# A change to a kernel

A Trainium2 kernel in raw Bass. Each change is traced through the code before it is run; then its result is given, and at the end why.

## The inputs

From the reference program:

~~~python
kernel_name = 'mk_prb_d1_jaxref_r8_c63ea5'
~~~

The reference program's inputs, by name, type and shape:

~~~text
L0_attn_x: float32 [4, 1024, 128]
L0_attn_W_attn: float32 [128, 384]
L0_attn_b_attn: float32 [384]
L0_attn_W_proj: float32 [128, 128]
L0_attn_b_proj: float32 [128]
L0_attn_score_gain: float32 []
L0_ffn_gate_w: float32 [128, 8]
L0_ffn_gate_b: float32 [8]
L0_ffn_w1: float32 [8, 128, 256]
L0_ffn_b1: float32 [8, 256]
L0_ffn_w2: float32 [8, 128, 256]
L0_ffn_b2: float32 [8, 256]
L0_ffn_wg: float32 [8, 256, 256]
L0_ffn_bg: float32 [8, 256]
L0_ffn_w3: float32 [8, 256, 128]
L0_ffn_b3: float32 [8, 128]
~~~

## The kernel

This version passes the check below. Parts that the changes do not touch are left out, as marked.

~~~python
from contextlib import ExitStack
import concourse.bass as bass
from concourse import mybir
F32 = mybir.dt.float32
BF16 = mybir.dt.bfloat16
I32 = mybir.dt.int32
ALU = mybir.AluOpType
ACT = mybir.ActivationFunctionType
AX = mybir.AxisListType.X
P = 128
LN_EPS = 1e-5
SMALL = 1e-6
HUGE = 1e30
TINY = 1e-37
HALF = 512
TERMS = ((0, 3, 0), (3, 5, 1), (5, 6, 2))
NK = 6
VW = 10
SUM_R, SUM_U = 8, 9
def wait(engine, semaphore, value):
    if isinstance(value, int) and value <= 0:
        return
    engine.wait_ge(semaphore, value)
def layer_kernel(nc, x, w_attn, b_attn, w_proj, b_proj, score_gain, gate_w, gate_b,
                 w1, b1, w2, b2, wg, bg, w3, b3, out):
    B, T, C = x.shape
    E, _, F = w1.shape
    H = 16
    D = C // H
    N = B * T
    NT = N // P
    TB = T // P
    assert C == P and D == 8 and F == 2 * P
    TOPK = 2
    NX = -(-(N * TOPK + E * (P - 1)) // P)
    NX += -NX % 4
    XW = C + 2
    NQ = B * H // 4
    CH = T // HALF
    STEPS = [(c, j) for c in range(CH) for j in range(TB) if P * j < HALF * (c + 1)]
    NS = len(STEPS)
    NH = 2 * NS
    LOW = [max(0, P * j - HALF * c) for c, j in STEPS]
    DIAG = [P * j >= HALF * c for c, j in STEPS]
    ND = 2 * sum(DIAG)
    masks_to = lambda y: y // NH * ND + sum(DIAG[z // 2] for z in range(y % NH + 1))
    PIECES, MCOLS = [], TB - 1
# ... lines 48 to 63 left out
    NP = len(PIECES)
    ENDS = [max(k for k in range(NS) if STEPS[k][0] == c) for c in range(CH)]
    LAST = [2 * max(k for k in range(NS) if STEPS[k][0] == c) + 1 for c in range(CH)]
    PLAN = ["V", "VA", "V", "VA", "V", "VA", "VA", "VA", "", "V", "", "", "V", "", "", "",
            "V", "VA", "V", "VA", "V", "VA", "VA", "VA"]
    PIECE_OF = [(h, e) for h in range(NH) for e in PLAN[h]]
    assert len(PIECE_OF) == NP
    R_POOL = {1, 3, 5, 7, 8, 10, 12, 14, 17, 19, 21, 23}
    RLAG, AVLAG = 2, 5
    NU, NW = 8, 8
    NSLOT, NPB = 5, 2
    QUAD_SLOTS = -(-4 * NS // NSLOT) * NSLOT
    slot_of = lambda n: n % (4 * NS) % NSLOT
    def slot_free(n):
        q, k = divmod(n, 4 * NS)
        v = q * QUAD_SLOTS + k - NSLOT
        return v // QUAD_SLOTS * 4 * NS + min(v % QUAD_SLOTS + 1, 4 * NS)
    def pieces_done(m, engine):
        q, k = divmod(m, NP)
        return q * sum(e == engine for _, e in PIECE_OF) + sum(e == engine for _, e in PIECE_OF[:k + 1])
    MID = NQ // 2 - 1
    def by_pool(i, y):
        if isinstance(i, int) and i == 0 and y < POOL_FROM:
            return False
        return y % NH in R_POOL
    POOL_FROM = 2 * NH - 8
    ROUTE_M, ROUTE_PLACES, ROUTE_STEPS = 13, 30, 33
    ctx = ExitStack()
    with ctx:
        def sb(name, shape, dt=F32):
            return ctx.enter_context(nc.sbuf_tensor(name, shape, dt))
        def sem(name):
            return ctx.enter_context(nc.semaphore(name))
        def dram(name, shape, dt=F32):
            return nc.dram_tensor(name, shape, dt, kind="Internal").ap()
        qk_d = dram("qk_stacked", [2, B * P, NK, T], BF16)
        v_d = dram("v_stationary", [NQ, P, TB, 4 * VW])
        y_d = dram("attention_of_v", [B * H, D, T])
        s_d = dram("sums_of_r_and_u", [2, CH, B * H, HALF])
        xs_d = dram("sorted_x", [NX * P, XW])
        ys_d = dram("weighted_y", [N * TOPK + 2 * P, C])
        ident = sb("ident", [P, P])
        tri = sb("earlier", [P, P])
        ones = sb("ones", [P, P])
# ... lines 108 to 122 left out
        gsign = sb("gsign", [P, 4])
        xn_row = sb("xn_row", [P, NT, XW])
        xn = xn_row[:, :, 0:C]
        empty = sb("empty", [P, 2, XW])
        row_info = sb("row_info", [P, NX, 2])
        row_to = [sb(f"row_to{i}", [P, 1], I32) for i in range(2)]
        logit = sb("logit", [P, NT, E])
        prob = sb("prob", [P, NT, 2])
        pos = sb("pos", [P, 2, NT], I32)
        te = sb("te", [P, NX + 4], I32)
        gate_v, gate_p = sb("gate_v", [P, 1]), sb("gate_p", [P, NX])
        msum = sb("msum", [P, NQ, 4, MCOLS])
        weights = ExitStack()
        w12, wgs, w3s, b12, bgs, b3s = [weights.enter_context(nc.sbuf_tensor(name, shape, F32)) for name, shape in (
# ... lines 137 to 140 left out
        x_t, xnT_all = [weights.enter_context(nc.sbuf_tensor(name, shape, F32)) for name, shape in (
            ("x_t", [P, NT, C]), ("xnT_all", [P, B, T]))]
        qkf = x_t[:, :, :].rearrange("p n c -> p (n c)").rearrange("p (a s t) -> p a s t", a=2, s=2)
        xnb = [weights.enter_context(nc.sbuf_tensor(f"xnb{i}", [P, TB, C], F32)) for i in range(2)]
        xnT = [weights.enter_context(nc.sbuf_tensor(f"xnT{i}", [P, T], F32)) for i in range(2)]
        vb = [weights.enter_context(nc.sbuf_tensor(f"vb{i}", [P, 4, TB, 4, VW], F32)) for i in range(2)]
        rest = weights.enter_context(nc.sbuf_tensor("rest", [P, 2, T], F32))
        weights.close()
        gat = sb("gat", [P, 2, NT, C])
        sb("rest_of_weights", [P, E * (7 * F + 3 * C) - 2 * NT * C])
        xt = [sb(f"xt{i}", [P, XW]) for i in range(2)]
        bank = [ctx.enter_context(nc.psum_tensor(f"bank{i}", [P, 2, HALF], F32)) for i in range(4)]
        c_pool, c_vec = sem("constants_pool"), sem("constants_vec")
        w_in, w_ffn = sem("small_weights_in"), sem("ffn_weights_in")
# ... lines 155 to 166 left out
        z_out, row_end, xs_out = sem("xs_emptied"), sem("row_ends"), sem("xs_scattered")
# ... lines 168 to 171 left out
        acc_ev = sem("acc_evacuated")
        y_out, s_out = [sem("y_stored0"), sem("y_stored1")], [sem("sums_stored0"), sem("sums_stored1")]
        p_ready, p_used = sem("piece_ready"), {"V": sem("piece_used_vec"), "A": sem("piece_used_act")}
        fx = [sem("ffn_x_in0"), sem("ffn_x_in1")]
        fy = [sem("ffn_y_out0"), sem("ffn_y_out1")]
        f = {n: sem("ffn_" + n) for n in
             ("tx", "cx", "mx", "bx", "z", "tz", "cz", "mg", "bg", "sl", "ts", "cs", "my", "by", "wy")}
        rows_in = sem("row_info_in")
# ... lines 180 to 183 left out
        NG, NG_POOL = 4, 1
# ... lines 185 to 188 left out
        def tmp(name, shape, dt=F32):
            return phase.enter_context(nc.sbuf_tensor(name, shape, dt))
# ... lines 191 to 203 left out
        phase.enter_context(nc.sbuf_tensor("before_parts", [P, (NU + NW) * 2 * HALF - (B - 1) * 3 * T], F32))
        parts = tmp("parts", [P, B, 2, 3, T], BF16)
        phase.close()
        U = [tmp(f"U{i}", [P, 2, HALF]) for i in range(NU)]
        W = [tmp(f"W{i}", [P, 2, HALF]) for i in range(NW)]
        yq = [tmp(f"yq{i}", [P, CH, HALF]) for i in range(2)]
        tmp("rest_of_parts", [P, 3 * T - 2 * CH * HALF])
        junk = [tmp(f"junk{i}", [P, HALF], BF16) for i in range(NPB)]
        QS = [tmp(f"QS{i}", [P, 2, T], BF16) for i in range(2)]
        KS = [tmp(f"KS{i}", [P, 4, T], BF16) for i in range(2)]
        VS = [tmp(f"VS{i}", [P, TB, 4, VW]) for i in range(2)]
        phase.close()
        tmp("before_experts", [P, (NU + NW // 2) * 2 * HALF])
        xT = [tmp(f"xT{i}", [P, C]) for i in range(2)]
        xb = [tmp(f"xb{i}", [P, 2 * F]) for i in range(2)]
        zb = [tmp(f"zb{i}", [P, F]) for i in range(2)]
        zT = [tmp(f"zT{i}", [P, 2, P]) for i in range(2)]
        gb = [tmp(f"gb{i}", [P, F]) for i in range(2)]
        sg = [tmp(f"sg{i}", [P, F]) for i in range(2)]
        sT = [tmp(f"sT{i}", [P, 2, P]) for i in range(2)]
        yb = [tmp(f"yb{i}", [P, C]) for i in range(2)]
        phase.close()
        mrow = tmp("mrow", [P, TB // CH, CH * B * H])
        sums = tmp("sums", [P, 2, HALF])
# ... lines 228 to 237 left out
        def rows_of(ap, n):
            return ap.to_broadcast([P, n])
        score = lambda n: bank[slot_of(n) // 2][:, slot_of(n) % 2, :]
        piece = lambda m: bank[2 + m % NPB][:, 1, :]
        def wait_pieces(engine):
            for e in "VA":
                engine.wait_ge(p_used[e], pieces_done(NP * NQ - 1, e))
        def rest_of(engine, b):
            for n in range(2):
                for s in (1, 0):
                    engine.wait_ge(part_a, 4 * b + 2 * n + 2 - s)
                    if n == 0:
                        wait(engine, part_p, 2 * b - s)
                    else:
                        engine.wait_ge(part_v, 4 * b + 2 - s)
                    engine.tensor_tensor(rest[:, s, :], rest[:, s, :] if n else qkf[:, b % 2, s, :],
                                         parts[:, b, s, n, :], ALU.subtract).then_inc(part_v, 1)
        def experts(engine, t):
            at = 4 * (t - 1) if not isinstance(t, int) or t else 0
            return nc.values_load_multi_w_load_instructions(
                te[0:1, at:at + 8] if isinstance(at, int) else te[0:1, bass.ds(at, 8)], engines=[engine],
                min_val=0, max_val=E - 1, skip_runtime_bounds_check_because="te is a minimum with E - 1")[1]
        block = ctx.enter_context(nc.Block())
        @block.sync
        def _(sp):
            for b in range(B):
                wait(sp, x_in, 16 * b)
                sp.dma_start(x_t[:, b * TB:(b + 1) * TB, :], x_v[:, b * TB:(b + 1) * TB, :]).then_inc(x_in, 16)
            sp.wait_ge(c_pool, 13)
            empty_rows = xs_d.rearrange("(k two p) c -> p k two c", two=2, p=P)
            for half in range(0, NX // 2, NX // 4):
                for two in range(2):
                    sp.dma_start(empty_rows[:, half:half + NX // 4, two, :],
                                 empty[:, two:two + 1, :].to_broadcast([P, NX // 4, XW])).then_inc(z_out, 16)
            with sp.Fori(0, B // 2) as i:
                for par in range(2):
                    sp.wait_ge(v_ev, i * 2 + par + 3)
# ... lines 275 to 277 left out
            def load_quad(q, par):
                for r in range(2):
                    rows = slice(64 * r, 64 * r + NK * D)
                    sp.dma_start(QS[par][rows, :, :], qk_q[0, q, r]).then_inc(qk_in[par], 16)
                    sp.dma_start(KS[par][rows, r::2, :], qk_q[1, q, r]).then_inc(qk_in[par], 16)
                sp.dma_start(VS[par][:, :, :, :].rearrange("p t g n -> p t (g n)"), v_d[q]).then_inc(qk_in[par], 16)
            def store_quad(q, i, par):
                sp.wait_ge(acc_ev, (q + 1) * CH)
                for g in range(4):
                    sp.dma_start(s_q[q, g], yq[par][32 * g + D:32 * g + VW, :, :]).then_inc(s_out[par], 16)
                for g in range(4):
                    sp.dma_start(y_d[q * 4 + g], yq[par][32 * g:32 * g + D, :, :].rearrange("p c n -> p (c n)"),
                                 ).then_inc(y_out[par], 16)
# ... lines 291 to 308 left out
            for e in range(E):
                sp.dma_start(wgs[:, e, :, :], wg[e].rearrange("(k p) n -> p k n", p=P)).then_inc(w_ffn, 16)
                sp.dma_start(w3s[:, e, :, :], w3[e].rearrange("(k p) n -> p k n", p=P)).then_inc(w_ffn, 16)
            for to, v, n in ((b12[:, :, 0:F], b1, F), (b12[:, :, F:2 * F], b2, F), (bgs[:, :, :], bg, F), (b3s[:, :, :], b3, C)):
                sp.dma_start(to, v.rearrange("(a e) n -> a e n", a=1).to_broadcast([P, E, n])).then_inc(w_ffn, 16)
            def next_quad(i, par):
                store_quad(i * 2 + par, i, par)
                sp.wait_ge(u_used, i * (2 * NH) + (par + 1) * NH)
                load_quad(i * 2 + (par + 2), par)
            with sp.Fori(0, MID - 1) as i:
                for par in range(2):
                    next_quad(i, par)
            sp.wait_ge(xs_out, 16 * TOPK * NT)
            sp.dma_start(row_info[:, :, :], xs_d.rearrange("(k p) c -> p k c", p=P)[:, :, C:XW]).then_inc(rows_in, 16)
            next_quad(MID - 1, 0)
            xs_t = xs_d.rearrange("(k p) c -> k p c", p=P)
            def ffn_sp(i, par):
                wait(sp, f["tx"], i - 1)
                sp.dma_start(xt[par][:, :], xs_t[i]).then_inc(fx[par], 16)
            for i in range(2):
                ffn_sp(i, i)
            sp.dma_start(xr[:, :, :], x_v).then_inc(x_again, 16)
            store_quad(2 * MID - 1, MID - 1, 1)
            with sp.Fori(1, NX // 2) as t:
                for par in range(2):
                    ffn_sp(t * 2 + par, par)
            load_quad(NQ - 1, 1)
            for par in range(2):
                sp.wait_ge(fy[par], 16 * NX // 2)
            y_v = ys_d[0:TOPK * N].rearrange("(k t p) c -> p k t c", k=TOPK, p=P)
            for n in range(NG):
                for k in range(TOPK):
# ... lines 341 to 358 left out
        def _(pool):
            pool.memset(ident[:, :], 0.0).then_inc(c_pool, 1)
            pool.memset(tri[:, :], 0.0).then_inc(c_pool, 1)
            pool.memset(ones[:, :], 1.0).then_inc(c_pool, 1)
            pool.memset(sel[:, :, :], 0.0).then_inc(c_pool, 1)
            pool.memset(empty[:, :, :], 0.0).then_inc(c_pool, 1)
            pool.wait_ge(c_pool, 5)
            pool.iota(empty[:, :, C], [[P, 2]], base=N * TOPK, channel_multiplier=1,
                      allow_small_or_imprecise_dtypes=True).then_inc(c_pool, 1)
            pool.affine_select(out=ident[:, :], in_=ident[:, :], compare_op=ALU.not_equal, fill=1.0, base=0,
                               pattern=[[-1, P]], channel_multiplier=1).then_inc(c_pool, 1)
            pool.affine_select(out=tri[:, :], in_=ones[:, :], compare_op=ALU.is_gt, fill=0.0, base=0,
                               pattern=[[1, P]], channel_multiplier=-1).then_inc(c_pool, 1)
            pool.affine_select(out=causal[:, :], in_=ones[:, :], compare_op=ALU.is_ge, fill=0.0, base=0,
                               pattern=[[1, P]], channel_multiplier=-1).then_inc(c_pool, 1)
            pool.affine_select(out=sel[:, :, :].rearrange("p a (m d) -> p a m d", d=D),
                               in_=sel[:, :, :].rearrange("p a (m d) -> p a m d", d=D), compare_op=ALU.not_equal, fill=1.0,
                               base=0, pattern=[[-H, CH * B], [-1, H], [0, D]], channel_multiplier=1).then_inc(c_pool, 1)
            pool.iota(iota8[:, :], [[1, E]], base=-E, channel_multiplier=0,
                      allow_small_or_imprecise_dtypes=True).then_inc(c_pool, 1)
            pool.iota(iota_t[:, :], [[P, NT]], base=0, channel_multiplier=0,
                      allow_small_or_imprecise_dtypes=True).then_inc(c_pool, 1)
            pool.iota(iota_x[:, :], [[1, NX + 4]], base=-1, channel_multiplier=0,
                      allow_small_or_imprecise_dtypes=True).then_inc(c_pool, 1)
            pool.wait_ge(c_pool, 13)
            rest_of(pool, 0)
            pool.wait_ge(z_out, 16 * 4)
            pool.wait_ge(route, ROUTE_STEPS)
            for k in range(TOPK):
                wait(pool, xs_out, 16 * k * NT)
                pool.iota(xn_row[:, :, C], [[P, NT]], base=k * N, channel_multiplier=1,
                          allow_small_or_imprecise_dtypes=True).then_inc(row_end, 1)
                pool.tensor_copy(xn_row[:, :, C + 1], prob[:, :, k]).then_inc(row_end, 1)
                pool.wait_ge(row_end, 2 * k + 2)
                for t in range(NT):
                    pool.indirect_dma_start(xs_d, bass.IndirectOffsetOnAxis(pos[:, k, t:t + 1], 0),
                                            xn_row[:, t, :], None).then_inc(xs_out, 16)
            def attention_pool(i, first, drain, start=0):
                for x in range(start, 2 * NH):
                    if not drain and DIAG[x % NH // 2]:
                        pool.wait_ge(w_done, i * (4 * NH) + 2 * (x + 1))
                        pool.tensor_tensor(W[x % NW][:, :, 0:P], W[x % NW][:, :, 0:P],
                                           causal[:, :].unsqueeze(1).to_broadcast([P, 2, P]),
                                           ALU.mult).then_inc(w_mask, 1)
                    y = x - 1
                    if (y < start and first) or (y >= 0 and drain) or not by_pool(i, y):
                        continue
                    w = HALF - LOW[y % NH // 2]
                    if DIAG[y % NH // 2]:
                        pool.wait_ge(w_mask, i * (2 * ND) + masks_to(y))
                    else:
                        pool.wait_ge(w_done, i * (4 * NH) + 2 * (y + 1))
                    pool.tensor_tensor(W[y % NW][:, :, 0:w], W[y % NW][:, :, 0:w], W[y % NW][:, :, 0:w],
                                       ALU.mult).then_inc(r_ready[y % NW], 1)
            pool.wait_ge(w_mask, masks_to(POOL_FROM - 1))
            attention_pool(0, True, False, POOL_FROM)
            with pool.Fori(1, MID) as i:
                attention_pool(i, False, False)
            attention_pool(MID, False, True)
            for b in range(B):
                with pool.Fori(b * NX // (2 * B), (b + 1) * NX // (2 * B)) as t:
                    for par in range(2):
                        pool.wait_ge(f["wy"], (t * 2 + par + 1) * 2)
                        pool.tensor_tensor(gate_p[:, bass.ds(t * 2 + par, 1)], ones[:, 0:1], ones[:, 0:1], ALU.mult)
                        pool.indirect_dma_start(ys_d, bass.IndirectOffsetOnAxis(row_to[par][:, :], 0),
                                                yb[par][:, :], None).then_inc(fy[par], 16)
                if b == 0:
                    pool.wait_ge(x_again, 16)
                    pool.wait_ge(w_late, 48)
                some = xr[:, b * TB:(b + 1) * TB, :]
                pool.tensor_tensor(some, some, bp[:, :].unsqueeze(1).to_broadcast([P, TB, C]), ALU.add).then_inc(res_x, 1)
            attention_pool(MID, True, False)
            attention_pool(MID + 1, False, True)
            for n in range(NG_POOL):
                tiles = slice(n * NT // NG, (n + 1) * NT // NG)
                pool.wait_ge(gathered[n], 16 * TOPK)
                for k in range(TOPK):
                    pool.wait_ge(res_x, B + n * TOPK + k)
                    pool.tensor_tensor(xr[:, tiles, :], xr[:, tiles, :], gat[:, k, tiles, :], ALU.add).then_inc(res_x, 1)
        @block.scalar
        def _(act):
# ... lines 440 to 455 left out
            with act.Fori(0, B // 2) as i:
                for par in range(2):
                    act.wait_ge(ln_v, i * 2 + (3 * B + 8 + par))
                    act.copy(xnb[par][:, :, :], xn[:, bass.ds(i * 2 * TB + par * TB, TB), :]).then_inc(xnb_ready, 1)
                for par in range(2):
                    act.wait_ge(tr_done, i * 2 + par + 1)
                    act.activation(xnT[par][:, :], flat[par], ACT.Identity,
                                   accum_out=ksum[:, bass.ds(i * 2 + par, 1)]).then_inc(xnT_ready, 1)
                for par in range(2):
                    act.wait_ge(g_mm, i * 2 + par + 1)
# ... lines 466 to 531 left out
            def msum_at(q, g, col):
                return msum[:, q, g, col:col + 1] if isinstance(q, int) else msum[:, bass.ds(q, 1), g, col]
# ... lines 534 to 565 left out
        def _(pe):
# ... lines 567 to 586 left out
            def k_and_q(b):
                pe.wait_ge(xnT_kept, b + 1)
                for s, done in ((1, k_mm), (0, q_mm)):
                    pe.wait_ge(qk_f, b * 2 + 2 - s)
                    if s == 1:
                        pe.matmul(bank[2][:, 0, 0:1], wa[:, C:2 * C], ksum[:, bass.ds(b, 1)],
                                  start=True, stop=True).then_inc(m_mm, 1)
                    for c in range(CH):
                        last = pe.matmul(bank[1 - s][:, c, :], wa[:, s * C:(s + 1) * C],
                                         xnT_all[:, bass.ds(b, 1), c * HALF:(c + 1) * HALF].rearrange("p a t -> p (a t)"),
                                         start=True, stop=True)
                    last.then_inc(done, 1)
# ... lines 599 to 607 left out
            def attention_pe(i, first, drain):
                for x in range(2 * NH):
                    par, h = divmod(x, NH)
                    if not drain:
                        c, j = STEPS[h // 2]
                        lo, p = LOW[h // 2], h % 2
                        if h == 0:
                            pe.wait_ge(qk_in[par], (i + 1) * (16 * 5))
                        for r in range(2):
                            wait(pe, w_done, i * (4 * NH) + slot_free(2 * x + r))
                            pe.matmul(score(2 * x + r)[:, 0:HALF - lo], KS[par][:, 2 * p + r, P * j:P * (j + 1)],
                                      QS[par][:, p, HALF * c + lo:HALF * (c + 1)], start=True, stop=True).then_inc(s_ready, 1)
                    for m, (at_h, e) in enumerate(PIECE_OF):
                        if not drain and at_h == h:
                            before = PIECE_OF[m - NPB][1]
                            wait(pe, p_used[before], i * pieces_done(2 * NP - 1, before)
                                 + pieces_done(par * NP + m - NPB, before))
                            at = 0
                            for g, n, k, w, _ in PIECES[m]:
                                last = pe.matmul(piece(m)[:, at:at + w], QS[par][:, g // 2, P * n:P * (n + 1)],
                                                 KS[par][:, g, k:k + w], start=True, stop=True)
                                at += w
                            last.then_inc(p_ready, 1)
                    y, z = x - AVLAG, x - AVLAG - 1
                    has_r = not ((y < 0 and first) or (y >= 0 and drain))
                    has_u = not ((z < 0 and first) or (z >= 0 and drain))
                    if has_r:
                        pe.wait_ge(r_ready[y % NW], i * (2 * NH // NW) + (y // NW + 1))
                    if has_u and z % NH not in LAST:
                        average(z, U[z % NU], True).then_inc(u_used, 1)
                    if has_r:
                        if STEPS[y % NH // 2][1] == 0 and y % 2 == 0:
                            wait(pe, acc_ev, i * (2 * CH) + (y // NH * CH + STEPS[y % NH // 2][0]))
                        average(y, W[y % NW], False).then_inc(r_used, 1)
                        if y % NH in LAST:
                            average(y, U[y % NU], True).then_inc(u_used, 1)
            def average(y, src, of_u):
                c, j = STEPS[y % NH // 2]
                lo = LOW[y % NH // 2]
                for r in range(2):
                    g = y % 2 * 2 + r
                    last = pe.matmul(bank[3][32 * g:32 * g + VW, 0, lo:HALF],
                                     usel[:, :] if of_u else VS[y // NH % 2][:, j, g, :], src[:, r, 0:HALF - lo],
                                     start=(j == 0 and not of_u), stop=(y % NH // 2 in ENDS and of_u),
                                     skip_group_check=True)
                return last
# ... lines 654 to 659 left out
            for e in "VA":
                pe.wait_ge(p_used[e], MID * pieces_done(2 * NP - 1, e))
            pe.wait_ge(w_done, MID * 4 * NH)
            pe.wait_ge(w_ffn, 16 * (2 * E + 6))
            def ffn_pe(i, t, par, lo, hi, expert):
                o = 1 - par
                if hi > 0:
                    pe.wait_ge(fx[par], (t + 1) * 16)
                    wait(pe, f["cx"], i)
                    pe.transpose(bank[0][:, 0, 0:P], xt[par][:, 0:C], ident[:, :]).then_inc(f["tx"], 1)
                if lo >= 1 and hi > -1:
                    e = expert(1)
                    pe.wait_ge(f["cx"], i)
                    wait(pe, f["bx"], i - 1)
                    pe.matmul(bank[0][:, 1, :], xT[o][:, :], w12[:, bass.ds(e, 1), :].rearrange("p a n -> p (a n)"),
                              start=True, stop=True).then_inc(f["mx"], 1)
                if lo >= 2 and hi > -2:
                    pe.wait_ge(f["z"], i - 1)
                    wait(pe, f["cz"], i - 2)
                    for k in range(2):
                        last = pe.transpose(bank[1][:, 0, k * P:(k + 1) * P], zb[par][:, k * P:(k + 1) * P], ident[:, :])
                    last.then_inc(f["tz"], 1)
                if lo >= 3 and hi > -3:
                    e = expert(3)
                    pe.wait_ge(f["cz"], i - 2)
                    wait(pe, f["bg"], i - 3)
                    for k in range(2):
                        last = pe.matmul(bank[1][:, 1, 0:F], zT[o][:, k, :],
                                         wgs[:, bass.ds(e, 1), k, :].rearrange("p a n -> p (a n)"),
                                         start=(k == 0), stop=(k == 1))
                    last.then_inc(f["mg"], 1)
                if lo >= 4 and hi > -4:
                    pe.wait_ge(f["sl"], i - 3)
                    wait(pe, f["cs"], i - 4)
                    for k in range(2):
                        last = pe.transpose(bank[2][:, 0, k * P:(k + 1) * P], sg[par][:, k * P:(k + 1) * P], ident[:, :])
                    last.then_inc(f["ts"], 1)
                if lo >= 5:
                    e = expert(5)
                    pe.wait_ge(f["cs"], i - 4)
                    wait(pe, f["by"], i - 5)
                    for k in range(2):
                        last = pe.matmul(bank[2][:, 1, 0:C], sT[o][:, k, :],
                                         w3s[:, bass.ds(e, 1), k, :].rearrange("p a n -> p (a n)"),
                                         start=(k == 0), stop=(k == 1))
                    last.then_inc(f["my"], 1)
            es = experts(mybir.EngineType.PE, 0)
            for i in range(8):
                ffn_pe(i, i // 2, i % 2, i, 1, lambda back: es[i - back + 1])
            with pe.Fori(2, NX // 4) as t:
                es = experts(mybir.EngineType.PE, t)
                for k in range(4):
                    ffn_pe(t * 4 + k, t * 2 + k // 2, k % 2, 9, 1, lambda back: es[k - back + 5])
            es = experts(mybir.EngineType.PE, NX // 4)
            for i in range(NX, NX + 5):
                ffn_pe(i, i // 2, i % 2, 9, NX - i, lambda back: es[min(i - NX - back + 5, 7)])
            pe.wait_ge(f["by"], NX)
            attention_pe(MID, True, False)
            attention_pe(MID + 1, False, True)
            wait_pieces(pe)
            pe.wait_ge(acc_ev, CH * NQ)
            pe.wait_ge(w_late, 48)
            pe.wait_ge(m_row, 1)
# ... lines 723 to 726 left out
            def scales(b):
                for c in range(CH):
                    last = pe.matmul(bank[b % 2][:, c, :], sel[:, c * B + b, :], fw[:, 0, :], start=True, stop=True)
                last.then_inc(rb_mm, 1)
            scales(0)
            scales(1)
            for b in range(B):
                pe.wait_ge(yn_ready, b + 1)
                for hb in range(2):
                    wait(pe, res_half, 2 * (b - 1) + hb + 1)
                    for t in range(4):
                        k = hb * 4 + t
# ... lines 739 to 744 left out
        def _(vec):
# ... lines 746 to 806 left out
            def chain(*instructions):
                steps[0] += 1
                instructions[-1].then_inc(route, 1)
                vec.wait_ge(route, steps[0])
# ... lines 811 to 872 left out
            chain(vec.reciprocal(prob[:, :, 0], rs[:, 6, :]))
            chain(vec.tensor_tensor(prob[:, :, 1], rs[:, 5, :], prob[:, :, 0], ALU.mult))
            assert steps[0] == ROUTE_STEPS, steps
            def attention_vec(i, masks=0, after=()):
                def mask(x):
                    if 0 <= x < masks and DIAG[x % NH // 2]:
                        vec.wait_ge(w_done, i * (4 * NH) + 2 * (x + 1))
                        vec.tensor_tensor(W[x % NW][:, :, 0:P], W[x % NW][:, :, 0:P],
                                          causal[:, :].unsqueeze(1).to_broadcast([P, 2, P]), ALU.mult).then_inc(w_mask, 1)
                for x in range(2 * NH):
                    par, h = divmod(x, NH)
                    for m, (at_h, e) in enumerate(PIECE_OF):
                        if at_h == h and e == "V":
                            q = i * 2 + par
                            vec.wait_ge(p_ready, q * NP + (m + 1))
                            at = 0
                            for g, n, k, w, col in PIECES[m]:
                                to = msum[:, q, g, col:col + 1] if isinstance(q, int) else msum[:, bass.ds(q, 1), g, col]
                                last = vec.tensor_scalar(junk[m % NPB][:, at:at + w], piece(m)[:, at:at + w], 0.0, None,
                                                         ALU.max, ALU.add, accum_out=to)
                                at += w
                            last.then_inc(p_used["V"], 1)
                    w = HALF - LOW[h // 2]
                    wait(vec, r_used, i * (2 * NH) + (x - NW + 1))
                    if x == NW // 2:
                        for stored in after:
                            vec.wait_ge(stored, 16 * NX // 2)
                    for r in range(2):
                        vec.wait_ge(u_ready, i * (4 * NH) + (2 * x + r + 1))
                        vec.scalar_tensor_tensor(W[x % NW][:, r, 0:w], score(2 * x + r)[:, 0:w], 0.0,
                                                 U[x % NU][:, r, 0:w], ALU.max, ALU.mult).then_inc(w_done, 1)
                    mask(x - 1)
                mask(2 * NH - 1)
# ... lines 906 to 909 left out
                attention_vec(i)
            vec.wait_ge(rows_in, 16)
            vec.wait_ge(w_ffn, 16 * (2 * E + 6))
            def ffn_vec(i, t, par, lo, hi, expert):
                o = 1 - par
                at_6 = bass.ds(i - 6, 1) if not isinstance(i, int) else slice(i - 6, i - 5)
                if lo >= 1 and hi > -1:
                    e = expert(1)
                    vec.wait_ge(f["mx"], i)
                    vec.tensor_tensor(xb[o][:, :], bank[0][:, 1, :], b12[:, bass.ds(e, 1), :].rearrange("p a n -> p (a n)"),
                                      ALU.add).then_inc(f["bx"], 1)
                    vec.wait_ge(f["bx"], i)
                    wait(vec, f["tz"], i - 2)
                    vec.tensor_tensor(zb[o][:, :], xb[o][:, 0:F], xb[o][:, F:2 * F], ALU.mult).then_inc(f["z"], 1)
                if lo >= 3 and hi > -3:
                    e = expert(3)
                    vec.wait_ge(f["mg"], i - 2)
                    wait(vec, f["sl"], i - 4)
                    vec.tensor_tensor(gb[o][:, :], bank[1][:, 1, 0:F], bgs[:, bass.ds(e, 1), :].rearrange("p a n -> p (a n)"),
                                      ALU.add).then_inc(f["bg"], 1)
                if lo >= 6:
                    vec.wait_ge(f["by"], i - 5)
                    vec.tensor_scalar(yb[par][:, :], yb[par][:, :], row_info[:, at_6, 1:2].rearrange("p a n -> p (a n)"), None,
                                      ALU.mult).then_inc(f["wy"], 1)
                    vec.tensor_copy(row_to[par][:, :], row_info[:, at_6, 0:1].rearrange("p a n -> p (a n)")).then_inc(f["wy"], 1)
                if lo >= 5 and hi > -5:
                    e = expert(5)
                    vec.wait_ge(f["my"], i - 4)
                    wait(vec, fy[o], (t + (par - 7) // 2 + 1) * 16)
                    vec.tensor_tensor(yb[o][:, :], bank[2][:, 1, 0:C], b3s[:, bass.ds(e, 1), :].rearrange("p a n -> p (a n)"),
                                      ALU.add).then_inc(f["by"], 1)
            es = experts(mybir.EngineType.DVE, 0)
            for i in range(8):
                ffn_vec(i, i // 2, i % 2, i, 1, lambda back: es[i - back + 1])
            with vec.Fori(2, NX // 4) as t:
                es = experts(mybir.EngineType.DVE, t)
                for k in range(4):
                    ffn_vec(t * 4 + k, t * 2 + k // 2, k % 2, 9, 1, lambda back: es[k - back + 5])
            es = experts(mybir.EngineType.DVE, NX // 4)
            for i in range(NX, NX + 6):
                ffn_vec(i, i // 2, i % 2, 9, NX - i, lambda back: es[min(i - NX - back + 5, 7)])
            attention_vec(MID, after=fy)
            vec.wait_ge(s_gain, 2)
            vec.reciprocal(gsign[:, 2:3], gsign[:, 1:2]).then_inc(s_gain, 1)
            wait_pieces(vec)
# ... lines 955 to 965 left out
            vec.wait_ge(s_gain, 4)
            vec.tensor_tensor(gsign[:, 3:4], gsign[:, 2:3], gsign[:, 2:3], ALU.mult).then_inc(s_gain, 1)
            vec.wait_ge(res_x, B)
            for n in range(NG_POOL, NG):
                vec.wait_ge(gathered[n], 16 * TOPK)
            tiles = slice(NG_POOL * NT // NG, NT)
            for k in range(TOPK):
                wait(vec, res_v, k)
                vec.tensor_tensor(xr[:, tiles, :], xr[:, tiles, :], gat[:, k, tiles, :], ALU.add).then_inc(res_v, 1)
            vec.wait_ge(fin_in, 32)
            vec.wait_ge(ms_t, 1)
            vec.tensor_tensor(fw[:, 1, :], sums[:, 1, :], bank[0][:, 0, :], ALU.add).then_inc(fin_v, 1)
            vec.wait_ge(fin_v, 1)
            vec.tensor_scalar(fw[:, 2, :], fw[:, 1, :], 2.0 / T, SMALL, ALU.mult, ALU.add).then_inc(fin_v, 1)
            vec.wait_ge(fin_v, 2)
            vec.wait_ge(s_gain, 5)
            vec.scalar_tensor_tensor(fw[:, 1, :], fw[:, 2, :], gsign[:, 3:4], fw[:, 2, :], ALU.mult, ALU.mult).then_inc(fin_v, 1)
            vec.wait_ge(fin_v, 3)
            vec.tensor_tensor(fw[:, 2, :], fw[:, 1, :], fw[:, 1, :], ALU.mult).then_inc(fin_v, 1)
            vec.wait_ge(fin_v, 4)
            vec.scalar_tensor_tensor(fw[:, 1, :], fw[:, 2, :], SMALL, sums[:, 0, :], ALU.mult, ALU.add).then_inc(fin_v, 1)
            vec.wait_ge(fin_v, 5)
            vec.tensor_scalar(fw[:, 2, :], fw[:, 1, :], TINY, None, ALU.max).then_inc(fin_v, 1)
            vec.wait_ge(fin_v, 6)
            vec.reciprocal(fw[:, 0, :], fw[:, 2, :]).then_inc(fin_v, 1)
            def scaled(b):
                vec.wait_ge(y_in[b], 16)
                vec.wait_ge(rb_mm, b + 1)
                vec.tensor_tensor(yT[b][:, :], yT[b][:, :], flat[b % 2], ALU.mult).then_inc(yn_ready, 1)
            scaled(0)
            vec.wait_ge(res_x, B + NG_POOL * TOPK)
# ... lines 997 to 1004 left out
_INS = ["L0_attn_x", "L0_attn_W_attn", "L0_attn_b_attn", "L0_attn_W_proj", "L0_attn_b_proj", "L0_attn_score_gain",
        "L0_ffn_gate_w", "L0_ffn_gate_b", "L0_ffn_w1", "L0_ffn_b1", "L0_ffn_w2", "L0_ffn_b2", "L0_ffn_wg",
        "L0_ffn_bg", "L0_ffn_w3", "L0_ffn_b3"]
def kernel(**inputs):
# ... lines 1009 to 1013 left out
    for name in _INS:
# ... lines 1015 to 1018 left out
        args.append(nc.dram_tensor("in_" + name, a.shape, mybir.dt.from_np(a.dtype), kind="ExternalInput").ap())
    shape = np.asarray(inputs["L0_attn_x"]).shape
    args.append(nc.dram_tensor("out", shape, F32, kind="ExternalOutput").ap())
# ... lines 1022 to 1025 left out
~~~

## The check

Each version is built for the chip and then run in the instruction-level simulator with its race detector on. The run must end, and the outputs must be finite and agree with the reference within bounds. A version can fail by a data race, a semaphore race, a deadlock, NaN or inf, wrong values, a read of memory that it has not written, or a refusal by the build. The simulator fills memory that was never written with NaN and refuses most reads of bytes that still belong to an earlier tile.

## Change 1, to the kernel above

~~~diff
--- before.py
+++ after.py
@@ -125,7 +125,7 @@
         xn = xn_row[:, :, 0:C]
         empty = sb("empty", [P, 2, XW])
         row_info = sb("row_info", [P, NX, 2])
-        row_to = [sb(f"row_to{i}", [P, 1], I32) for i in range(2)]
+        row_to = [sb(f"row_to{i}", [P, 1], I32) for i in range(4)]
         logit = sb("logit", [P, NT, E])
         prob = sb("prob", [P, NT, 2])
         pos = sb("pos", [P, 2, NT], I32)
@@ -148,7 +148,7 @@
         weights.close()
         gat = sb("gat", [P, 2, NT, C])
         sb("rest_of_weights", [P, E * (7 * F + 3 * C) - 2 * NT * C])
-        xt = [sb(f"xt{i}", [P, XW]) for i in range(2)]
+        xt = [sb(f"xt{i}", [P, XW]) for i in range(4)]
         bank = [ctx.enter_context(nc.psum_tensor(f"bank{i}", [P, 2, HALF], F32)) for i in range(4)]
         c_pool, c_vec = sem("constants_pool"), sem("constants_vec")
         w_in, w_ffn = sem("small_weights_in"), sem("ffn_weights_in")
@@ -172,8 +172,8 @@
         acc_ev = sem("acc_evacuated")
         y_out, s_out = [sem("y_stored0"), sem("y_stored1")], [sem("sums_stored0"), sem("sums_stored1")]
         p_ready, p_used = sem("piece_ready"), {"V": sem("piece_used_vec"), "A": sem("piece_used_act")}
-        fx = [sem("ffn_x_in0"), sem("ffn_x_in1")]
-        fy = [sem("ffn_y_out0"), sem("ffn_y_out1")]
+        fx = [sem(f"ffn_x_in{i}") for i in range(4)]
+        fy = [sem(f"ffn_y_out{i}") for i in range(4)]
         f = {n: sem("ffn_" + n) for n in
              ("tx", "cx", "mx", "bx", "z", "tz", "cz", "mg", "bg", "sl", "ts", "cs", "my", "by", "wy")}
         rows_in = sem("row_info_in")
@@ -207,21 +207,21 @@
         U = [tmp(f"U{i}", [P, 2, HALF]) for i in range(NU)]
         W = [tmp(f"W{i}", [P, 2, HALF]) for i in range(NW)]
         yq = [tmp(f"yq{i}", [P, CH, HALF]) for i in range(2)]
-        tmp("rest_of_parts", [P, 3 * T - 2 * CH * HALF])
+        yb = [tmp(f"yb{i}", [P, C]) for i in range(4)]
+        tmp("rest_of_parts", [P, 3 * T - 2 * CH * HALF - 4 * C])
         junk = [tmp(f"junk{i}", [P, HALF], BF16) for i in range(NPB)]
         QS = [tmp(f"QS{i}", [P, 2, T], BF16) for i in range(2)]
         KS = [tmp(f"KS{i}", [P, 4, T], BF16) for i in range(2)]
         VS = [tmp(f"VS{i}", [P, TB, 4, VW]) for i in range(2)]
         phase.close()
-        tmp("before_experts", [P, (NU + NW // 2) * 2 * HALF])
+        xb = [tmp(f"xb{i}", [P, 2 * F]) for i in range(2)]
         xT = [tmp(f"xT{i}", [P, C]) for i in range(2)]
-        xb = [tmp(f"xb{i}", [P, 2 * F]) for i in range(2)]
         zb = [tmp(f"zb{i}", [P, F]) for i in range(2)]
+        tmp("between_experts", [P, (NU + 1) * 2 * HALF - 2 * (2 * F + C + F)])
         zT = [tmp(f"zT{i}", [P, 2, P]) for i in range(2)]
         gb = [tmp(f"gb{i}", [P, F]) for i in range(2)]
         sg = [tmp(f"sg{i}", [P, F]) for i in range(2)]
         sT = [tmp(f"sT{i}", [P, 2, P]) for i in range(2)]
-        yb = [tmp(f"yb{i}", [P, C]) for i in range(2)]
         phase.close()
         mrow = tmp("mrow", [P, TB // CH, CH * B * H])
         sums = tmp("sums", [P, 2, HALF])
@@ -322,19 +322,21 @@
             sp.dma_start(row_info[:, :, :], xs_d.rearrange("(k p) c -> p k c", p=P)[:, :, C:XW]).then_inc(rows_in, 16)
             next_quad(MID - 1, 0)
             xs_t = xs_d.rearrange("(k p) c -> k p c", p=P)
-            def ffn_sp(i, par):
-                wait(sp, f["tx"], i - 1)
-                sp.dma_start(xt[par][:, :], xs_t[i]).then_inc(fx[par], 16)
-            for i in range(2):
+            def ffn_sp(i, k):
+                wait(sp, f["tx"], i - 3)
+                sp.dma_start(xt[k][:, :], xs_t[i]).then_inc(fx[k], 16)
+            for i in range(4):
                 ffn_sp(i, i)
+            store_quad(2 * MID - 1, MID - 1, 1)
+            for i in range(4, 8):
+                ffn_sp(i, i % 4)
             sp.dma_start(xr[:, :, :], x_v).then_inc(x_again, 16)
-            store_quad(2 * MID - 1, MID - 1, 1)
-            with sp.Fori(1, NX // 2) as t:
-                for par in range(2):
-                    ffn_sp(t * 2 + par, par)
+            with sp.Fori(2, NX // 4) as t:
+                for k in range(4):
+                    ffn_sp(t * 4 + k, k)
             load_quad(NQ - 1, 1)
-            for par in range(2):
-                sp.wait_ge(fy[par], 16 * NX // 2)
+            for stored in fy:
+                sp.wait_ge(stored, 16 * NX // 4)
             y_v = ys_d[0:TOPK * N].rearrange("(k t p) c -> p k t c", k=TOPK, p=P)
             for n in range(NG):
                 for k in range(TOPK):
@@ -416,12 +418,12 @@
                 attention_pool(i, False, False)
             attention_pool(MID, False, True)
             for b in range(B):
-                with pool.Fori(b * NX // (2 * B), (b + 1) * NX // (2 * B)) as t:
-                    for par in range(2):
-                        pool.wait_ge(f["wy"], (t * 2 + par + 1) * 2)
-                        pool.tensor_tensor(gate_p[:, bass.ds(t * 2 + par, 1)], ones[:, 0:1], ones[:, 0:1], ALU.mult)
-                        pool.indirect_dma_start(ys_d, bass.IndirectOffsetOnAxis(row_to[par][:, :], 0),
-                                                yb[par][:, :], None).then_inc(fy[par], 16)
+                with pool.Fori(b * NX // 4 // B, (b + 1) * NX // 4 // B) as t:
+                    for k in range(4):
+                        pool.wait_ge(f["wy"], (t * 4 + k + 1) * 2)
+                        pool.tensor_tensor(gate_p[:, bass.ds(t * 4 + k, 1)], ones[:, 0:1], ones[:, 0:1], ALU.mult)
+                        pool.indirect_dma_start(ys_d, bass.IndirectOffsetOnAxis(row_to[k][:, :], 0),
+                                                yb[k][:, :], None).then_inc(fy[k], 16)
                 if b == 0:
                     pool.wait_ge(x_again, 16)
                     pool.wait_ge(w_late, 48)
@@ -661,12 +663,12 @@
                 pe.wait_ge(p_used[e], MID * pieces_done(2 * NP - 1, e))
             pe.wait_ge(w_done, MID * 4 * NH)
             pe.wait_ge(w_ffn, 16 * (2 * E + 6))
-            def ffn_pe(i, t, par, lo, hi, expert):
-                o = 1 - par
+            def ffn_pe(i, t, k, lo, hi, expert):
+                par, o = k % 2, 1 - k % 2
                 if hi > 0:
-                    pe.wait_ge(fx[par], (t + 1) * 16)
+                    pe.wait_ge(fx[k], (t + 1) * 16)
                     wait(pe, f["cx"], i)
-                    pe.transpose(bank[0][:, 0, 0:P], xt[par][:, 0:C], ident[:, :]).then_inc(f["tx"], 1)
+                    pe.transpose(bank[0][:, 0, 0:P], xt[k][:, 0:C], ident[:, :]).then_inc(f["tx"], 1)
                 if lo >= 1 and hi > -1:
                     e = expert(1)
                     pe.wait_ge(f["cx"], i)
@@ -676,43 +678,43 @@
                 if lo >= 2 and hi > -2:
                     pe.wait_ge(f["z"], i - 1)
                     wait(pe, f["cz"], i - 2)
-                    for k in range(2):
-                        last = pe.transpose(bank[1][:, 0, k * P:(k + 1) * P], zb[par][:, k * P:(k + 1) * P], ident[:, :])
+                    for h in range(2):
+                        last = pe.transpose(bank[1][:, 0, h * P:(h + 1) * P], zb[par][:, h * P:(h + 1) * P], ident[:, :])
                     last.then_inc(f["tz"], 1)
                 if lo >= 3 and hi > -3:
                     e = expert(3)
                     pe.wait_ge(f["cz"], i - 2)
                     wait(pe, f["bg"], i - 3)
-                    for k in range(2):
-                        last = pe.matmul(bank[1][:, 1, 0:F], zT[o][:, k, :],
-                                         wgs[:, bass.ds(e, 1), k, :].rearrange("p a n -> p (a n)"),
-                                         start=(k == 0), stop=(k == 1))
+                    for h in range(2):
+                        last = pe.matmul(bank[1][:, 1, 0:F], zT[o][:, h, :],
+                                         wgs[:, bass.ds(e, 1), h, :].rearrange("p a n -> p (a n)"),
+                                         start=(h == 0), stop=(h == 1))
                     last.then_inc(f["mg"], 1)
                 if lo >= 4 and hi > -4:
                     pe.wait_ge(f["sl"], i - 3)
                     wait(pe, f["cs"], i - 4)
-                    for k in range(2):
-                        last = pe.transpose(bank[2][:, 0, k * P:(k + 1) * P], sg[par][:, k * P:(k + 1) * P], ident[:, :])
+                    for h in range(2):
+                        last = pe.transpose(bank[2][:, 0, h * P:(h + 1) * P], sg[par][:, h * P:(h + 1) * P], ident[:, :])
                     last.then_inc(f["ts"], 1)
                 if lo >= 5:
                     e = expert(5)
                     pe.wait_ge(f["cs"], i - 4)
                     wait(pe, f["by"], i - 5)
-                    for k in range(2):
-                        last = pe.matmul(bank[2][:, 1, 0:C], sT[o][:, k, :],
-                                         w3s[:, bass.ds(e, 1), k, :].rearrange("p a n -> p (a n)"),
-                                         start=(k == 0), stop=(k == 1))
+                    for h in range(2):
+                        last = pe.matmul(bank[2][:, 1, 0:C], sT[o][:, h, :],
+                                         w3s[:, bass.ds(e, 1), h, :].rearrange("p a n -> p (a n)"),
+                                         start=(h == 0), stop=(h == 1))
                     last.then_inc(f["my"], 1)
             es = experts(mybir.EngineType.PE, 0)
             for i in range(8):
-                ffn_pe(i, i // 2, i % 2, i, 1, lambda back: es[i - back + 1])
+                ffn_pe(i, i // 4, i % 4, i, 1, lambda back: es[i - back + 1])
             with pe.Fori(2, NX // 4) as t:
                 es = experts(mybir.EngineType.PE, t)
                 for k in range(4):
-                    ffn_pe(t * 4 + k, t * 2 + k // 2, k % 2, 9, 1, lambda back: es[k - back + 5])
+                    ffn_pe(t * 4 + k, t, k, 9, 1, lambda back: es[k - back + 5])
             es = experts(mybir.EngineType.PE, NX // 4)
             for i in range(NX, NX + 5):
-                ffn_pe(i, i // 2, i % 2, 9, NX - i, lambda back: es[min(i - NX - back + 5, 7)])
+                ffn_pe(i, i // 4, i % 4, 9, NX - i, lambda back: es[min(i - NX - back + 5, 7)])
             pe.wait_ge(f["by"], NX)
             attention_pe(MID, True, False)
             attention_pe(MID + 1, False, True)
@@ -873,7 +875,7 @@
             chain(vec.reciprocal(prob[:, :, 0], rs[:, 6, :]))
             chain(vec.tensor_tensor(prob[:, :, 1], rs[:, 5, :], prob[:, :, 0], ALU.mult))
             assert steps[0] == ROUTE_STEPS, steps
-            def attention_vec(i, masks=0, after=()):
+            def attention_vec(i, masks=0):
                 def mask(x):
                     if 0 <= x < masks and DIAG[x % NH // 2]:
                         vec.wait_ge(w_done, i * (4 * NH) + 2 * (x + 1))
@@ -894,9 +896,6 @@
                             last.then_inc(p_used["V"], 1)
                     w = HALF - LOW[h // 2]
                     wait(vec, r_used, i * (2 * NH) + (x - NW + 1))
-                    if x == NW // 2:
-                        for stored in after:
-                            vec.wait_ge(stored, 16 * NX // 2)
                     for r in range(2):
                         vec.wait_ge(u_ready, i * (4 * NH) + (2 * x + r + 1))
                         vec.scalar_tensor_tensor(W[x % NW][:, r, 0:w], score(2 * x + r)[:, 0:w], 0.0,
@@ -910,8 +909,8 @@
                 attention_vec(i)
             vec.wait_ge(rows_in, 16)
             vec.wait_ge(w_ffn, 16 * (2 * E + 6))
-            def ffn_vec(i, t, par, lo, hi, expert):
-                o = 1 - par
+            def ffn_vec(i, t, k, lo, hi, expert):
+                par, o = k % 2, 1 - k % 2
                 at_6 = bass.ds(i - 6, 1) if not isinstance(i, int) else slice(i - 6, i - 5)
                 if lo >= 1 and hi > -1:
                     e = expert(1)
@@ -929,26 +928,26 @@
                                       ALU.add).then_inc(f["bg"], 1)
                 if lo >= 6:
                     vec.wait_ge(f["by"], i - 5)
-                    vec.tensor_scalar(yb[par][:, :], yb[par][:, :], row_info[:, at_6, 1:2].rearrange("p a n -> p (a n)"), None,
+                    vec.tensor_scalar(yb[k - 2][:, :], yb[k - 2][:, :], row_info[:, at_6, 1:2].rearrange("p a n -> p (a n)"), None,
                                       ALU.mult).then_inc(f["wy"], 1)
-                    vec.tensor_copy(row_to[par][:, :], row_info[:, at_6, 0:1].rearrange("p a n -> p (a n)")).then_inc(f["wy"], 1)
+                    vec.tensor_copy(row_to[k - 2][:, :], row_info[:, at_6, 0:1].rearrange("p a n -> p (a n)")).then_inc(f["wy"], 1)
                 if lo >= 5 and hi > -5:
                     e = expert(5)
                     vec.wait_ge(f["my"], i - 4)
-                    wait(vec, fy[o], (t + (par - 7) // 2 + 1) * 16)
-                    vec.tensor_tensor(yb[o][:, :], bank[2][:, 1, 0:C], b3s[:, bass.ds(e, 1), :].rearrange("p a n -> p (a n)"),
+                    wait(vec, fy[k - 1], (t + (k - 9) // 4 + 1) * 16)
+                    vec.tensor_tensor(yb[k - 1][:, :], bank[2][:, 1, 0:C], b3s[:, bass.ds(e, 1), :].rearrange("p a n -> p (a n)"),
                                       ALU.add).then_inc(f["by"], 1)
             es = experts(mybir.EngineType.DVE, 0)
             for i in range(8):
-                ffn_vec(i, i // 2, i % 2, i, 1, lambda back: es[i - back + 1])
+                ffn_vec(i, i // 4, i % 4, i, 1, lambda back: es[i - back + 1])
             with vec.Fori(2, NX // 4) as t:
                 es = experts(mybir.EngineType.DVE, t)
                 for k in range(4):
-                    ffn_vec(t * 4 + k, t * 2 + k // 2, k % 2, 9, 1, lambda back: es[k - back + 5])
+                    ffn_vec(t * 4 + k, t, k, 9, 1, lambda back: es[k - back + 5])
             es = experts(mybir.EngineType.DVE, NX // 4)
             for i in range(NX, NX + 6):
-                ffn_vec(i, i // 2, i % 2, 9, NX - i, lambda back: es[min(i - NX - back + 5, 7)])
-            attention_vec(MID, after=fy)
+                ffn_vec(i, i // 4, i % 4, 9, NX - i, lambda back: es[min(i - NX - back + 5, 7)])
+            attention_vec(MID)
             vec.wait_ge(s_gain, 2)
             vec.reciprocal(gsign[:, 2:3], gsign[:, 1:2]).then_inc(s_gain, 1)
             wait_pieces(vec)
~~~

### Trace

1. The hunks, in order.
- `row_to`, `xt`, `fx` and `fy` go from two to four entries.
- `yb` becomes four tiles after `yq`, and `rest_of_parts` shrinks by 4*C.
- `xb`, `xT`, `zb` move to the front of the phase. `between_experts` replaces `before_experts`, and zT, gb, sg, sT follow it.
- `ffn_sp` waits `f["tx"]` at i - 3. The `xr` load and `store_quad` change places, and the loop unrolls by four.
- The pool scatter loop unrolls by four, with slots k.
- `ffn_pe` takes k, and its inner loops use h.
- `attention_vec` loses `after` and its `fy` waits.
- `ffn_vec` uses `yb[k - 1]`, `yb[k - 2]`, `row_to[k - 2]` and a new `fy` count.

2. Constants. `qkf` views x_t [P,NT,C] as 2*2*T. The two hb halves of four t give TB = 8, so T = 1024, CH = 2, NT = 32, B = 4. STEPS has 4 + 8 = 12 entries, so NH = 24, matching PLAN. NQ = 16, MID = 7. NX is a multiple of four; with E = 8 it is 72.

3. Layout in floats. U is 0..8191 and W is 8192..16383. yq is 16384..18431, yb 18432..18943, and the filler is 3072 - 2048 - 512 = 512, ending at 19456 as before, so junk, QS, KS and VS do not move. Experts: xb 0..1023 (U0), xT 1024..1279 and zb 1280..1791 (U1). The filler is 9*1024 - 2*(512 + 128 + 256) = 7424, ending at 9216, which is the start of W1. zT and gb fill W1; sg and sT fill W2. Growth outside the phase is two xt of 520 bytes and two 4-byte row_to per partition. The growth is small and the total cannot be formed from the printed lines.

4. Does an expert write hit U0, U1, W1 or W2 while drained attention still uses them? DVE writes xb after `vec.wait_ge(f["mx"], i)`. That matmul follows every drained `average` on PE, and the Trainium skill's TensorE page says matmuls start and complete in program order. DVE's own reads of U are covered by `pe.wait_ge(w_done, MID * 4 * NH)` before any expert matmul. Squares by Pool or ACT in W were awaited through `r_ready` before `average`. ACT's writes to xT, zT, sg and sT are in ffn_act, partly left out; each consumes PE or DVE results produced after that same point.

5. Does the resumed attention overwrite live expert data? ACT writes U[0] from a score. PE issues those scores only after `pe.wait_ge(f["by"], NX)`. That is the last bias add, and it needs all `my`, hence all `cs`, `ts`, `sl`, `mg`, `cz`, `tz` and `z`. So reads of xb by DVE, of xT, zb, zT, sg and sT by PE, and of gb by ACT are over. DVE's W[1] and W[2] writes wait `u_ready`, which lies further down the same chain. Both directions are closed.

6. Is the removed `after` wait still needed? It guarded W4..W7, where yb lay under the scatter DMA. yb is now above yq, outside U and W, and attention has no name at 18432..18943. The older tenant is the tail of `parts`. Its b = 3 data had to reach qk_d before quads 12 and 13 could be loaded and run, both before the experts; the store lines are left out. Later tenants: SP waits all four `fy` at 16*18 = 288 before the gathers. Lines 228 to 237, the final layout, are left out, and no printed writer reaches yb earlier.

7. SP ring. Tiles 0..3 wait for nothing. Tile 4 into xt[0] waits tx >= 1, so transpose 0 is complete. Tile 40 waits 37, so transpose 36 is complete. Tile 71 waits 68, covering 67. Each `fx[k]` therefore has one DMA in flight. PE for tile 5 waits fx[1] >= 32, for tile 40 fx[0] >= 176, for tile 71 fx[3] >= 288. These match the load counts.

8. Could `store_quad(13)` ahead of tiles 4..7 block? It waits acc_ev >= 28, supplied by the drain before the experts, so it needs no tile. The xr load then needs tx >= 4, and tiles 0..3 are loaded already. Its consumers wait `x_again`; moving it later exposes no earlier overwrite.

9. `load_quad(NQ - 1, 1)` now follows tx >= 68 rather than 70. Either value means PE has passed quad 13, so QS[1], KS[1] and VS[1] are free.

10. DVE slots. At i = 5, k = 1: tile 0, yb[0], count 0 + (-8)//4 + 1 = -1, skipped. At i = 8, t = 2, k = 0: tile 3, yb[-1] = yb[3], wait (2 - 3 + 1)*16 = 0, in register form and met at once; tile 3 is that slot's first use. At i = 9: tile 4, yb[0], wait 16, so scatter 0 has landed. At i = 40: tile 35, yb[3], wait 8*16 = 128; 35//4 = 8. At i = 76, t = 19, k = 0: tile 71, yb[3], wait 17*16 = 272. Correct.

11. Scaling uses tile i - 6. i = 6 gives slot 0, i = 8 gives yb[-2] = yb[2] for tile 2, and i = 77 gives yb[-1] for tile 71. Is row_to overwritten under a scatter? Tile 4's row_to[0] is written at i = 10, one round after DVE waited fy[0] >= 16 at i = 9. Tile 71's at i = 77 follows the wait at i = 76. Closed.

12. Pool ranges are b*72//4//4: 0, 4, 9, 13, 18, covering 18 trips of four. wy waits run 2, 4, ..., 144, matching two increments per tile. gate_p columns stay below 72. Each slot gets 18 scatters, and DVE's wait leaves one in flight per `fy`.

13. Deadlock at Pool's stop after b = 0? Pool pauses after 16 tiles for `x_again` and `w_late`. DVE can then add biases through tile 19 and stalls at tile 20. The old form paused after 18 with two slots, also stalling at tile 20. xr is issued after tile 7, well before. `w_late`'s issuer is left out, and its margin is unchanged.

14. Names. In `ffn_pe` the renamed h loops leave k intact, and `par, o = k % 2, 1 - k % 2` is set first, so xT[o], zb[par] and the rest keep old parity. ffn_act still alternates by two, which suits them. The lambda's k is the caller's and is used in the same trip. Operands stay in the same memories on the same engines.

15. No fault stands. The riskiest new access is xb and xT lying in U0 and U1, which ACT rewrites when attention resumes; `pe.wait_ge(f["by"], NX)` ahead of the scores closes it. What remains is the unseen lines and a small SBUF growth. A pass is forecast.

Verdict before the run: it passes the check (chance of passing: 87 in 100).

### Result

The version failed with a data race.

~~~text
RaceCondition: Single-core race (core 0)
WRITE(weighted_y) without proper synchronization with prior op WRITE(weighted_y) that updates ffn_y_out0 to 288, but this WRITE only waited on ffn_y_out0 >= 272. Both are SDMA packets (numbered per (queue, engine) ring, over the whole run, in the order their producers registered them): prior is packet #132 on SWDGE queue 0 (qPoolDynamic) engine 0; current is packet #134 on SWDGE queue 0 (qPoolDynamic) engine 0: same ring (engine 0), but no packet from #132 up to (not including) #134 carries DMB or WB, and a bit on the later packet itself orders nothing before it. Remedy: DMB or WB on the earli [cut]
Prior Instruction I-1218 :  PL DMACopy out=[dt.float32@weighted_y_set:[[128, 8448], [1, 128]]] in=[dt.float32@yb0_set:[[128, 128], [1, 128]], dt.int32@row_to0_set:[[1, 128], [1, 1]], R[Pool_last_index_1216]] queue=qPoolDynamic mode=Copy oob_is_err=True cce_op=AluOpType.bypass single_packet=False ant_dge_precooked=False  update:S[ffn_y_out0]+=16
Current Instruction I-1244 :  PL DMACopy out=[dt.float32@weighted_y_set:[[128, 8448], [1, 128]]] in=[dt.float32@yb2_set:[[128, 128], [1, 128]], dt.int32@row_to2_set:[[1, 128], [1, 1]], R[Pool_last_index_1242]] queue=qPoolDynamic mode=Copy oob_is_err=True cce_op=AluOpType.bypass single_packet=False ant_dge_precooked=False  update:S[ffn_y_out2]+=16
~~~

## Trying a fix

The message sets the write of `weighted_y` from `yb2`/`row_to2`, which waited `ffn_y_out0` >= 272, against the write from `yb0`/`row_to0` that raises it to 288. With 18 scatters per slot these are tiles 70 and 68. The remedy text is cut. Padding rows take their destination from `pool.iota(empty[:, :, C], [[P, 2]], ...)`: N*TOPK + P*(tile % 2) + p. Tiles 68 and 70 therefore name the same spare rows wherever both hold padding. With two slots, the wait for the slot's last scatter also ordered equal parity. `fy` with four entries covers distance 4 only. Step 10 checked `yb` reuse, not these destinations. The repair must give spare rows the period of the slots. A Pool wait for tile i - 2 would also order them, but would give back the deeper scatter queue.

~~~diff
--- before.py
+++ after.py
@@ -102,5 +102,5 @@
         s_d = dram("sums_of_r_and_u", [2, CH, B * H, HALF])
         xs_d = dram("sorted_x", [NX * P, XW])
-        ys_d = dram("weighted_y", [N * TOPK + 2 * P, C])
+        ys_d = dram("weighted_y", [N * TOPK + 4 * P, C])
         ident = sb("ident", [P, P])
         tri = sb("earlier", [P, P])
@@ -124,5 +124,5 @@
         xn_row = sb("xn_row", [P, NT, XW])
         xn = xn_row[:, :, 0:C]
-        empty = sb("empty", [P, 2, XW])
+        empty = sb("empty", [P, 4, XW])
         row_info = sb("row_info", [P, NX, 2])
         row_to = [sb(f"row_to{i}", [P, 1], I32) for i in range(4)]
@@ -149,5 +149,5 @@
         gat = sb("gat", [P, 2, NT, C])
         sb("rest_of_weights", [P, E * (7 * F + 3 * C) - 2 * NT * C])
-        xt = [sb(f"xt{i}", [P, XW]) for i in range(4)]
+        xt = [empty[:, i, :] for i in range(4)]
         bank = [ctx.enter_context(nc.psum_tensor(f"bank{i}", [P, 2, HALF], F32)) for i in range(4)]
         c_pool, c_vec = sem("constants_pool"), sem("constants_vec")
@@ -265,9 +265,8 @@
                 sp.dma_start(x_t[:, b * TB:(b + 1) * TB, :], x_v[:, b * TB:(b + 1) * TB, :]).then_inc(x_in, 16)
             sp.wait_ge(c_pool, 13)
-            empty_rows = xs_d.rearrange("(k two p) c -> p k two c", two=2, p=P)
-            for half in range(0, NX // 2, NX // 4):
-                for two in range(2):
-                    sp.dma_start(empty_rows[:, half:half + NX // 4, two, :],
-                                 empty[:, two:two + 1, :].to_broadcast([P, NX // 4, XW])).then_inc(z_out, 16)
+            empty_rows = xs_d.rearrange("(k four p) c -> p k four c", four=4, p=P)
+            for four in range(4):
+                sp.dma_start(empty_rows[:, :, four, :],
+                             empty[:, four:four + 1, :].to_broadcast([P, NX // 4, XW])).then_inc(z_out, 16)
             with sp.Fori(0, B // 2) as i:
                 for par in range(2):
@@ -366,5 +365,5 @@
             pool.memset(empty[:, :, :], 0.0).then_inc(c_pool, 1)
             pool.wait_ge(c_pool, 5)
-            pool.iota(empty[:, :, C], [[P, 2]], base=N * TOPK, channel_multiplier=1,
+            pool.iota(empty[:, :, C], [[P, 4]], base=N * TOPK, channel_multiplier=1,
                       allow_small_or_imprecise_dtypes=True).then_inc(c_pool, 1)
             pool.affine_select(out=ident[:, :], in_=ident[:, :], compare_op=ALU.not_equal, fill=1.0, base=0,
~~~

Tiles 1, 2 or 3 apart now use different spare rows; tiles 4 apart share a slot and its `fy` wait. Four fills still make `z_out` 64, and `c_pool` stays 13. Placing `xt` in `empty` offsets its growth in SBUF. Its loads follow `xs_out`, which follows Pool's wait on `z_out`, so the fills have finished reading. An unseen use of `empty`, or a later race this one hid, remains the risk; a pass is likely. Chance of passing: 84 in 100.

The patched version passed the check.

The pass shows the reported race between the two writes gone, in the simulator only; the patched version was not run on a chip. It cures the fault: tiles that share spare rows again share an `fy` semaphore, and all four slots stay. It adds no wait. `empty` and `xt` now share storage, so the rows of zeros do not outlive the first tile loads. That no left-out line needs them later is likely, and the pass agrees. No run tested the sharing alone.

## Why change 1 failed

The rule, by the Trainium skill's DMA page: within one queue of one engine, a later packet's write is not ordered after an earlier packet's write. Where both write the same rows, a wait for the earlier DMA's completion before the later DMA is issued, on the issuing engine or on another engine whose semaphore the issuer then waits for, orders them. Before the change, DVE's wait on `fy[o]`, ahead of the bias add into `yb`, reached Pool through `wy` and so supplied it for the destinations too.

On a chip the order of the writes is just as undefined, but `y_v = ys_d[0:TOPK * N]` leaves the spare rows out. That is read from the code, not run.

The trace in hindsight. Step 12 went wrong by omission. It noted that DVE's wait "leaves one in flight per `fy`", which makes up to four in total, and never asked where they write. Steps 6, 10 and 11 treated the `fy` waits as guards of the sources `yb` and `row_to` alone.

The printed code gave the warning: `2 * P` spare rows in `ys_d`, and `empty_rows` split by `two=2`, beside a Pool loop now four slots deep.

Step 10 also has a slip: at i = 5 the call passes `i // 4` = 1, so the count is 1 + (-8)//4 + 1 = 0, not -1. The wait is skipped either way. Step 15's "No fault stands" and its choice of riskiest access fall with step 12.

To carry over. When a ring of scatter slots gets deeper, list the destination rows of all the DMAs that can now be in flight, dummy rows for padding included. Where a spare region is sized or indexed by the old slot count, either let it grow with the ring or order the DMAs that share its rows by a completion wait.
